# A change to a kernel

A Trainium2 kernel in Tile. Each change is traced through the code before it is run; then its result is given, and at the end why.

## The inputs

From the reference program:

~~~python
kernel_name = 'mk_adj_resnorm_d2_adj_512_93d0dd'
def setup_inputs(seed: int = 0):
    np.random.seed(seed)
    _w = jnp.asarray
    def _rec_inputs():
        import jax
        import jax.numpy as jnp
        _gk = jax.random.key(seed)
        x = -0.0002928 + 1 * jax.random.normal(jax.random.fold_in(_gk, 1), (4096, 512), jnp.float32)
        _a = jax.random.bernoulli(jax.random.fold_in(_gk, 2), 0.00390625, (4096, 4096))
        _a = jnp.logical_or(_a, jnp.swapaxes(_a, -1, -2))
        _a = jnp.logical_or(_a, jnp.eye(4096, dtype=bool))
        _af = _a.astype(jnp.float32)
        _af = _af * jax.random.uniform(jax.random.fold_in(_gk, 3), (4096, 4096), jnp.float32, 0.05, 5.41998)
        adj = _af
        return x, adj
    x, adj = _rec_inputs()
    def _L0_gnn_setup():
        import jax, jax.numpy as jnp
        import numpy as np
        N = 8192
        D = 512
        EPS = 1e-12
        key = jax.random.key(seed)
        k1, k2 = jax.random.split(key)
        cur = jax.random.normal(k1, (N, D), dtype=jnp.float32)
        incidence_m = jax.random.normal(k2, (N, N), dtype=jnp.float32)
        return {'cur': cur, 'incidence_m': incidence_m}
    _L0_gnn_all = _L0_gnn_setup()
    _L0_gnn_in = {k: v for k, v in _L0_gnn_all.items() if k in ()}
    del _L0_gnn_all
    def _L1_gnn_setup():
        import jax, jax.numpy as jnp
        import numpy as np
        N = 4096
        D_IN = 512
        D_OUT = 512
        key = jax.random.key(seed)
        k1, k2, k3 = jax.random.split(key, 3)
        X = jax.random.normal(k1, (N, D_IN), dtype=jnp.float32)
        A = jax.random.uniform(k2, (N, N), dtype=jnp.float32)
        W = jax.random.normal(k3, (D_OUT, D_IN), dtype=jnp.float32) * (1.0 / np.sqrt(D_IN))
        return {'X': X, 'A': A, 'W': W}
    _L1_gnn_all = _L1_gnn_setup()
    _L1_gnn_in = {k: v for k, v in _L1_gnn_all.items() if k in ('W', )}
    del _L1_gnn_all
    return {
        "x": x,
        "adj": adj,
        "L1_gnn_W": _L1_gnn_in["W"],
    }
~~~

## The kernel

This version passes the check below.

~~~python
from contextlib import ExitStack
import concourse.bass as bass
import concourse.tile as tile
from concourse import mybir
from concourse._compat import with_exitstack
from concourse.masks import make_identity
F32 = mybir.dt.float32
BF16 = mybir.dt.bfloat16
AF = mybir.ActivationFunctionType
ALU = mybir.AluOpType
P = 128
LN_EPS = 1e-5
EPS = 1e-12
A12, A11, A22, A21 = range(4)
B11, B21, B22, T1, T2, T3, T4 = range(7)
S3, S1, S2, S4 = range(4)
@with_exitstack
def tile_adj_resnorm_d2(
    ctx: ExitStack,
    tc: tile.TileContext,
    x: bass.AP,
    adj: bass.AP,
    adj_q: bass.AP,
    adj_r: bass.AP,
    diag: bass.AP,
    w_t: bass.AP,
    out: bass.AP,
):
    nc = tc.nc
    N, D = x.shape
    H = D // 2
    NB = N // P
    NP = NB // 2
    ND = D // P
    CK = 4
    NC = NP // CK
    CW = CK * P
    W = H + 2
    NAT = 512
    NT = N // NAT
    NQ = NB // 4
    SW = 512
    NS = NQ * P // SW
    SB = SW // P
    ctx.enter_context(tc.manual_schedule())
    const = ctx.enter_context(tc.tile_pool(name="const", bufs=1))
    small = ctx.enter_context(tc.tile_pool(name="small", bufs=4))
    psum = ctx.enter_context(tc.tile_pool(name="psum", bufs=1, space=bass.MemoryType.PSUM))
    dram = ctx.enter_context(tc.tile_pool(name="dram", bufs=1, space=bass.MemoryType.DRAM))
    ring = ctx.enter_context(tc.tile_pool(name="ring", bufs=3))
    work = ctx.enter_context(tc.tile_pool(name="work", bufs=2))
    rows = ctx.enter_context(tc.tile_pool(name="rows", bufs=1))
    def bank(m):
        return psum.tile([P, D], F32, tag=f"q{m}", name=f"q{m}")
    def spare():
        return bank(7)
    def row_tile(tag, bufs, shape=(P, D)):
        return rows.tile(list(shape), F32, tag=tag, name=tag, bufs=bufs)
    ident = const.tile([P, P], F32, name="ident")
    make_identity(nc, ident)
    eps_t = const.tile([P, 1], F32, name="eps_t")
    nc.gpsimd.memset(eps_t, LN_EPS)
    tiny = const.tile([P, 1], F32, name="tiny")
    nc.gpsimd.memset(tiny, -(2.0 ** -63))
    half_n = const.tile([P, 1], F32, name="half_n")
    nc.gpsimd.memset(half_n, N / 2)
    nc.scalar.activation(small.tile([P, 1], F32, name="sd"), eps_t, AF.Sqrt)
    dscale = const.tile([P, NB], F32, name="dscale")
    nscale = const.tile([P, NB], F32, name="nscale")
    nc.gpsimd.dma_start(out=dscale, in_=diag)
    x1_rows = [dram.tile([P, D], F32, name=f"x1_{b}") for b in range(NB)]
    outer_b = {k: [dram.tile([7, 2, P, 4, P], F32, name=f"ob{k}_{g}") for g in range(NQ // 2)] for k in (2, 3)}
    outer_1 = [dram.tile([NQ // CK, 2 * CK, P, 4, SW], F32, name=f"oa{s}") for s in range(NS)]
    outer_2 = {(s, kk, m): dram.tile([P, 4, SW], F32, name=f"oa{s}_{kk}_{m}")
               for s in range(NS) for kk in range(NQ) for m in (S2, S4)}
    def outer_sums(t, b11, b12, b21, b22):
        nc.vector.tensor_sub(t[:, 0, :], b11, b12)
        nc.vector.tensor_sub(t[:, 2, :], b22, b12)
        rest_of_sums(t, b21, b22)
    def rest_of_sums(t, b21, b22):
        nc.vector.scalar_tensor_tensor(t[:, 1, :], t[:, 0, :], -1.0, b22, op0=ALU.mult, op1=ALU.subtract)
        nc.vector.tensor_add(t[:, 3, :], b21, t[:, 1, :])
    def in_outer(k, j, ops):
        kk, half = j % NQ, j // NQ
        ap = outer_b[k][kk // 2][ops, kk % 2, :, 2 * half:2 * half + 2, :]
        return ap.rearrange("o p q d -> p o (q d)")
    def split(y):
        return y.rearrange("p (o d) -> p o d", o=2)
    def statistics(parts):
        st = small.tile([P, 2, 6], F32, name="st")
        for i, y in enumerate(parts):
            nc.vector.bn_stats(st[:, i, :], y)
        mv = small.tile([P, 2], F32, name="mv")
        nc.vector.bn_aggr(mv, st[:, 0:len(parts), :])
        sd = small.tile([P, 1], F32, name="sd")
        nc.scalar.activation(sd, mv[:, 1:2], AF.Sqrt, bias=eps_t)
        return mv, sd
    def normalise(y, mv, sd):
        rs = small.tile([P, 1], F32, name="rs")
        nc.vector.reciprocal(rs, sd)
        nb = small.tile([P, 1], F32, name="nb")
        nc.vector.scalar_tensor_tensor(nb, mv[:, 0:1], -1.0, rs, op0=ALU.mult, op1=ALU.mult)
        nc.scalar.activation(y, y, AF.Identity, scale=rs, bias=nb)
    def add_up(s, a):
        w = a.shape[2]
        nc.vector.tensor_add(s[:, S3:S1 + 1, :], a[:, A11:A22 + 1, :],
                             a[:, A21, :].unsqueeze(1).to_broadcast([P, 2, w]))
        nc.vector.tensor_add(s[:, S2, :], a[:, A11, :], s[:, S1, :])
        nc.vector.tensor_add(s[:, S4, :], a[:, A12, :], s[:, S2, :])
    def add_identity(pair):
        nc.vector.tensor_add(pair, pair, ident.unsqueeze(1).to_broadcast([P, 2, P]))
    TAIL = 3
    LA = 2
    ORDER = {2: (4, 5, 1, 6, 7, 2, 3), 3: (2, 3, 5, 1, 6, 7, 4)}
    OPERAND = {1: B11, 2: B21, 3: B22, 4: T4, 5: T1, 6: T2, 7: T3}
    QUARTER = {1: A11, 2: A12, 4: A22}
    RAISES = {1: A11, 2: A12, 6: A11, 3: A12}
    EARLY = NQ // 2
    DONE = {(2, 7): 1, (2, 3): 0, (3, 6): 0, (3, 4): 1}
    steps = [(k, s, p, kk) for k in (2, 3) for s in range(NS) for p in ORDER[k] for kk in range(NQ)]
    groups = [st[:3] + (st[3] // 2,) for st in steps[::2]]
    pools = {}
    completed = set()
    resident, loaded, ready, raw_b, sums_b = {}, {}, {}, {}, {}
    made = {"a": 0, "s": 0, "load": 0, "load_b": 0}
    going = []
    queue, pairs, later, deferred, raises = [], [], [], [], []
    def fresh():
        i = made["a"]
        made["a"] += 1
        turn = pools["turn"]
        return turn[i % len(turn)].tile([P, 4, SW], F32, tag="a", name="a")
    def load(n):
        k, s, p, kk = steps[n]
        if (k == 2 and p in (3, 6) and kk < EARLY):
            return
        a = fresh() if k == 3 or p != 5 else None
        if p in (5, 7):
            if a is None:
                a = resident[kk] = pools["resident"].tile([P, 4, SW], F32, name=f"r{kk}")
            nc.sync.dma_start(out=a, in_=outer_1[s][kk // CK, (S1 if p == 5 else S3) * CK + kk % CK])
        elif k == 3 and p in (3, 6):
            nc.sync.dma_start(out=a, in_=outer_2[s, kk, S2 if p == 6 else S4])
        else:
            nc.sync.dma_start(out=a, in_=adj_r[s, RAISES.get(p, A22), kk])
        loaded[n] = a
    def complete(n):
        k, s, p, kk = steps[n]
        a = loaded.get(n)
        if a is not None and n not in completed and kk // SB == s and (p in (1, 4) or (k == 2 and p == 6)):
            add_identity(a[:, A11:A22 + 1, (kk % SB) * P:(kk % SB + 1) * P])
        completed.add(n)
    def prepare(n):
        k, s, p, kk = steps[n]
        for i in range(n, len(steps) if n == len(steps) - TAIL else n + 1):
            complete(i)
        a = loaded.pop(n, None)
        r = resident[kk] if k == 2 and p != 4 and p != 7 else None
        if k == 2 and p in (3, 6):
            if a is not None:
                nc.vector.tensor_add(r, r, a)
            nc.gpsimd.dma_start(out=outer_2[s, kk, S2 if p == 6 else S4], in_=r)
            a = r
        i = made["s"]
        made["s"] += 1
        sm = (work, pools["work"], work)[i % 3].tile([P, 4, SW], F32, tag="s", name="s")
        add_up(sm, a)
        if k == 2 and p in (1, 2) and kk < EARLY:
            raises.append(lambda: nc.vector.tensor_add(r, r, a))
        ready[n] = a, sm
    def load_b(g):
        k, s, p, i = groups[g]
        t = pools["tops"].tile([P, 2, 4, P], F32, name="tr", bufs=3)
        nc.sync.dma_start(out=t, in_=outer_b[k][i][OPERAND[p]].rearrange("t p q d -> p t q d"))
        raw_b[g] = t
    def sum_b(g):
        b = raw_b[g]
        t = pools["tops"].tile([P, 2, 4, P], F32, name="ts", bufs=2)
        nc.vector.tensor_sub(t[:, :, 0:2, :], b[:, :, 0:4:3, :], b[:, :, 1:2, :].to_broadcast([P, 2, 2, P]))
        nc.vector.scalar_tensor_tensor(t[:, :, 2, :], t[:, :, 0, :], -1.0, b[:, :, 3, :], op0=ALU.mult, op1=ALU.subtract)
        nc.vector.tensor_add(t[:, :, 3, :], b[:, :, 2, :], t[:, :, 2, :])
        sums_b[g] = t
    def factors(n):
        kk = steps[n][3]
        a, sm = ready.pop(n)
        b, t = (y[n // 2][:, kk % 2] for y in (raw_b, sums_b))
        return (
            (a[:, A11, :], b[:, 0, :]), (a[:, A12, :], b[:, 2, :]), (sm[:, S2, :], t[:, 2, :]),
            (sm[:, S1, :], t[:, 0, :]), (sm[:, S3, :], t[:, 1, :]), (sm[:, S4, :], b[:, 3, :]),
            (a[:, A22, :], t[:, 3, :]),
        )
    def multiply2(n, acc, between):
        kk = steps[n][3]
        for m, (right, left) in enumerate(factors(n)):
            if m in between:
                between[m]()
            nc.tensor.matmul(acc[m], left, right, start=(kk == 0), stop=(kk == NQ - 1))
    def load_up_to(n):
        while made["load"] <= min(n, len(steps) - 1):
            load(made["load"])
            made["load"] += 1
    def load_b_up_to(g):
        while made["load_b"] <= min(g, len(groups) - 1):
            load_b(made["load_b"])
            made["load_b"] += 1
    scope = ExitStack()
    feats_pools = [scope.enter_context(tc.tile_pool(name=f"feats{g}", bufs=1)) for g in range(NP // 2)]
    w1_pool = scope.enter_context(tc.tile_pool(name="w1", bufs=2))
    pools["turn"], pools["work"] = [ring] * 2, work
    ones_b = w1_pool.tile([P, P], BF16, name="ones_b", bufs=1)
    nc.gpsimd.memset(ones_b, 1.0)
    ones_f = w1_pool.tile([P, P], F32, name="ones_f", bufs=1)
    nc.gpsimd.memset(ones_f, 1.0)
    chunks, sums, slots, counts, scale, natural = {}, {}, {}, {}, {}, {}
    xr = {}
    mask = w1_pool.tile([P, 2, CW], F32, name="mask", bufs=1)
    def load_chunk(n):
        a = ring.tile([P, 4, CW], F32, tag="a", name="a")
        nc.sync.dma_start(out=a, in_=adj_q[n // NC, n % NC])
        chunks[n] = a
    def load_x(kk):
        s = slots[kk]
        lo, hi = x[kk * P:(kk + 1) * P, :], x[(kk + NP) * P:(kk + NP + 1) * P, :]
        nc.sync.dma_start(out=s[:, B11:T4 + 1:T4, 0:H], in_=split(lo))
        nc.sync.dma_start(out=s[:, B21:B22 + 1, 0:H], in_=split(hi))
    def build(g):
        s = feats[g][:, :, :, 0:H]
        nc.vector.tensor_sub(s[:, :, T1:T3 + 1:2, :], s[:, :, B11:B22 + 1:2, :],
                             s[:, :, T4:T4 + 1, :].to_broadcast([P, 2, 2, H]))
        nc.vector.scalar_tensor_tensor(s[:, :, T2, :], s[:, :, T1, :], -1.0, s[:, :, B22, :], op0=ALU.mult, op1=ALU.subtract)
    def build_last(g):
        s = feats[g][:, :, :, 0:H]
        nc.vector.tensor_add(s[:, :, T4, :], s[:, :, B21, :], s[:, :, T2, :])
    def signs(y, a, accum=None):
        nc.scalar.activation(y, a, AF.Sign, bias=tiny, scale=2.0 ** 64, accum_out=accum)
    def to_scale(n, total):
        nc.scalar.activation(n, total, AF.Sqrt, bias=half_n, scale=0.5)
    def count_half(h, c, ps):
        m = w1_pool.tile([P, 2, CW], F32, name="sr", bufs=2).bitcast(BF16)[:, :, 0:CW]
        signs(m, chunks[c][:, 2 * h:2 * h + 2, :])
        for z in range(2):
            nc.tensor.matmul(ps, ones_b, m[:, z, :], start=(c + z == 0), stop=(c == NC - 1 and z == 1))
    def idle_products(times):
        for _ in range(times):
            nc.tensor.matmul(bank(2), ones_b, idle, start=True, stop=True)
    def scale_half(h, ps):
        n = scale[0][:, h, :]
        nc.vector.tensor_reduce(n, ps.rearrange("p (b i) -> p i b", i=P), axis=mybir.AxisListType.X, op=ALU.add)
        to_scale(n, n)
        nc.vector.tensor_scalar(n, n, EPS, None, op0=ALU.max)
        nc.vector.reciprocal(n, n)
    tiles = iter([(j, h, t) for j in range(1, NP) for h in range(2) for t in range(NT)])
    waiting = []
    def load_natural():
        key = next(tiles, None)
        if key is None:
            return
        j, h, t = key
        b = j + h * NP
        nat = w1_pool.tile([P, NAT], F32, tag="nat", name="nat", bufs=5)
        nc.sync.dma_start(out=nat, in_=adj[b * P:(b + 1) * P, t * NAT:(t + 1) * NAT])
        waiting.append((key, nat))
    def count(times):
        for _ in range(times):
            if not waiting:
                return
            (j, h, t), nat = waiting.pop(0)
            if j not in counts:
                counts[j] = w1_pool.tile([P, 2, NT], F32, name="cnt")
            signs(nat, nat, counts[j][:, h, t:t + 1])
            load_natural()
    def spread(j, part):
        if part == 0:
            n = w1_pool.tile([P, 2], F32, name="n", bufs=2)
            nc.vector.tensor_reduce(n, counts.pop(j), axis=mybir.AxisListType.X, op=ALU.add)
            to_scale(n, n)
            scale[j] = n
        elif part == 1:
            n = scale.pop(j)
            nc.vector.tensor_scalar(n, n, EPS, None, op0=ALU.max)
            nc.vector.reciprocal(n, n)
            d = w1_pool.tile([P, 2, P], F32, name="d", bufs=1)
            for h in range(2):
                nc.vector.tensor_scalar(d[:, h, :], ident, n[:, h:h + 1], None, op0=ALU.mult)
            scale[j] = d
        elif part == 3:
            n = scale.pop(j)
            nc.vector.tensor_scalar(n, n, EPS, None, op0=ALU.max)
            nc.vector.reciprocal(n, n)
            row = dram.tile([P, 2], F32, name=f"sc{j}")
            nc.gpsimd.dma_start(out=row, in_=n)
            s = w1_pool.tile([P, P, 2], F32, name="sc")
            nc.gpsimd.dma_start(out=s.rearrange("p i h -> p (i h)"), in_=row.rearrange("i h -> (i h)").partition_broadcast(P))
            scale[j] = s.rearrange("p i h -> p h i")
        else:
            d = scale.pop(j)
            ps = spare()
            nc.tensor.matmul(ps[:, 0:2 * P], ones_f, d.rearrange("p h i -> p (h i)"), start=True, stop=True)
            scale[j] = w1_pool.tile([P, 2, P], F32, name="sc")
            nc.scalar.copy(scale[j].rearrange("p h i -> p (h i)"), ps[:, 0:2 * P])
    def raw_sums(n, between=None):
        j, c = divmod(n, NC)
        a, sr = chunks[n], w1_pool.tile([P, 2, CW], F32, name="sr", bufs=2)
        nc.vector.tensor_add(sr, a[:, A11:A22 + 1, :], a[:, A21, :].unsqueeze(1).to_broadcast([P, 2, CW]))
        if j // CK == c:
            add_identity(sr[:, :, (j % CK) * P:(j % CK + 1) * P])
        if between is not None:
            between()
        q = ((A11, A12), (A21, A22))[j // NQ][c * CK // NQ]
        i0 = j % SB * P
        dst = outer_1[j % NQ // SB][c % (NQ // CK), :, :, q, i0:i0 + P].rearrange("k p i -> p k i")
        nc.gpsimd.dma_start(out=dst, in_=sr.rearrange("p m (k i) -> p (m k) i", i=P))
    def masks(n, h, cols):
        y, z, s = mask[:, :, cols], chunks[n][:, 2 * h:2 * h + 2, cols], scale[n // NC][:, h, :]
        if cols == slice(0, CW):
            parts = [[v.rearrange("p q (b i) -> p (q b) i", i=P) for v in (y, z)]]
        else:
            parts = [[v[:, q, :].rearrange("p (b i) -> p b i", i=P) for v in (y, z)] for q in range(2)]
        for m, v in parts:
            nc.vector.scalar_tensor_tensor(m, v, 0.0, s.unsqueeze(1).to_broadcast(list(v.shape)),
                                           op0=ALU.is_gt, op1=ALU.mult)
        return y, z
    def to_inc(n, h):
        y, z = masks(n, h, slice(0, CW))
        nc.vector.tensor_add(z, z, y)
    def upper_inc(c, cols):
        y, z = masks(c, 0, cols)
        nc.vector.tensor_add(inc11[:, c, cols], z[:, A11, :], y[:, A11, :])
        nc.vector.tensor_add(z[:, A12, :], z[:, A12, :], y[:, A12, :])
    def prepare1(n, between=None):
        if n not in early:
            raw_sums(n, between)
        sums[n] = work.tile([P, 4, CW], F32, tag="s", name="s")
        for h in range(2):
            to_inc(n, h)
        add_up(sums[n], chunks[n])
    def multiply1(n, acc, then=None):
        c = n % NC
        a, s = chunks.pop(n), sums.pop(n)
        for i in range(CK):
            kk = c * CK + i
            b = slots[kk]
            cols = slice(i * P, (i + 1) * P)
            if then is not None and i == CK - 1:
                then()
            for m, (left, right, w) in enumerate((
                (a[:, A11, cols], B11, W), (a[:, A12, cols], B21, W), (s[:, S2, cols], T2, H),
                (s[:, S1, cols], T1, W), (s[:, S3, cols], T3, H), (s[:, S4, cols], B22, H),
                (a[:, A22, cols], T4, H),
            )):
                nc.tensor.matmul(acc[m][:, 0:w], left, b[:, right, 0:w], start=(kk == 0), stop=(kk == NP - 1))
    def multiply_plain(h, c, acc, then={}):
        a = chunks[c]
        for i in range(CK):
            kk = c * CK + i
            cols = slice(i * P, (i + 1) * P)
            if i in then:
                then[i]()
            k1, k2 = (a[:, A21, cols], a[:, A22, cols]) if h else (inc11[:, c, cols], a[:, A12, cols])
            for left, ops in ((k1, (B11, T4)), (k2, (B21, B22))):
                for y, op, w in zip(acc, ops, (W, H)):
                    nc.tensor.matmul(y[:, 0:w], left, slots[kk][:, op, 0:w], start=(kk == 0 and left is k1),
                                     stop=(kk == NP - 1 and left is k2))
    def take(h, acc):
        y = row_tile("z", 2)
        nc.scalar.copy(y[:, 0:H], acc[0][:, 0:H])
        nc.scalar.copy(y[:, H:D], acc[1][:, 0:H])
        nc.scalar.copy(deg0[:, h:h + 1], acc[0][:, H:H + 1])
        return y
    def combine(acc):
        q1, q2, q6, q5, q7, q3, q4 = acc
        top, low = row_tile("z", 2), row_tile("z", 2)
        p1, p5 = row_tile("p1", 1)[:, 0:W], row_tile("p5", 1)[:, 0:W]
        u2, u3 = row_tile("u2", 1)[:, 0:H], row_tile("u3", 1)[:, 0:H]
        deg = small.tile([P, 2], F32, name="deg", bufs=2)
        nc.scalar.copy(p1, q1[:, 0:W])
        nc.vector.tensor_add(top[:, 0:H], q2[:, 0:H], p1[:, 0:H])
        nc.vector.tensor_add(deg[:, 0:1], q2[:, H:H + 1], p1[:, H:H + 1])
        nc.vector.tensor_add(u2, q6[:, 0:H], p1[:, 0:H])
        nc.scalar.copy(p5, q5[:, 0:W])
        nc.vector.tensor_add(u3, q7[:, 0:H], u2)
        nc.vector.tensor_add(u2, u2, p5[:, 0:H])
        nc.vector.tensor_add(top[:, H:D], q3[:, 0:H], u2)
        nc.vector.tensor_sub(low[:, 0:H], q4[:, 0:H], u3)
        nc.vector.scalar_tensor_tensor(low[:, H:D], u3, -1.0, p5[:, 0:H], op0=ALU.mult, op1=ALU.subtract)
        nc.vector.tensor_copy(deg[:, 1:2], p5[:, H:H + 1])
        return top, low, deg
    def load_rows(j):
        for h in range(2):
            b = j + h * NP
            xr[h] = row_tile("y", 2)
            nc.gpsimd.dma_start(out=xr[h], in_=x[b * P:(b + 1) * P, :])
    def layer0(j, C):
        rd = small.tile([P, 2], F32, name="rd", bufs=2)
        nc.vector.reciprocal(rd, C[2])
        stats = []
        for h in range(2):
            y = C[h]
            nc.vector.scalar_tensor_tensor(y, y, rd[:, h:h + 1], xr.pop(h), op0=ALU.mult, op1=ALU.add)
            stats.append(statistics([y]))
        for h in range(2):
            normalise(C[h], *stats[h])
            nc.gpsimd.dma_start(out=x1_rows[j + h * NP], in_=C[h])
    def operands(j, C):
        top, low, _ = C
        t = row_tile("t", 1, (P, 4, H))
        outer_sums(t, top[:, 0:H], top[:, H:D], low[:, 0:H], low[:, H:D])
        nc.gpsimd.dma_start(out=in_outer(2, j, slice(B11, B11 + 1)), in_=top[:, 0:H].unsqueeze(1))
        nc.gpsimd.dma_start(out=in_outer(2, j, slice(B21, B22 + 1)), in_=split(low))
        nc.gpsimd.dma_start(out=in_outer(2, j, slice(T1, T4 + 1)), in_=t)
    feats = [pool.tile([P, 2, 7, W], F32, name=f"b{g}") for g, pool in enumerate(feats_pools)]
    for kk in range(NP):
        slots[kk] = feats[kk // 2][:, kk % 2]
    for n in range(NC):
        chunks[n] = ring.tile([P, 4, CW], F32, tag="a", name="a") if n < NC - 1 else \
            work.tile([P, 4, CW], F32, tag="s", name="s")
    inc11 = work.tile([P, 4, CW], F32, tag="s", name="s")
    scale[0] = w1_pool.tile([P, 2, P], F32, name="sc")
    deg0 = small.tile([P, 2], F32, name="deg", bufs=2)
    def load_half(h, c):
        nc.sync.dma_start(out=chunks[c][:, 2 * h:2 * h + 2, :], in_=adj_q[0, c][:, 2 * h:2 * h + 2, :])
    for c in range(NC):
        load_half(0, c)
    ps = spare()
    nc.gpsimd.memset(feats[-1][:, 1, T2, 0:H], 1.0)
    idle = feats[-1][:, 1, T2, 0:H].bitcast(BF16)
    for c in range(NC):
        count_half(0, c, ps)
        idle_products((0, 3, 0, 8)[c])
    for kk in range(10):
        load_x(kk)
    for c in range(NC):
        load_half(1, c)
    for kk in range(10, NP):
        load_x(kk)
    for s in feats:
        nc.gpsimd.memset(s[:, :, B11:B21 + 1, H:W], 1.0)
        nc.gpsimd.memset(s[:, :, T1, H:W], 1.0)
    for _ in range(5):
        load_natural()
    top, low = [bank(0), bank(1)], [bank(6), bank(5)]
    scale_half(0, ps)
    upper_inc(0, slice(0, P))
    upper_inc(0, slice(P, CW))
    upper_inc(1, slice(0, CW))
    multiply_plain(0, 0, top)
    build(0)
    upper_inc(2, slice(0, CW))
    multiply_plain(0, 1, top)
    build(1)
    build(2)
    upper_inc(3, slice(0, CW))
    ps = spare()
    multiply_plain(0, 2, top, {i: lambda i=i: [count_half(1, c, ps) for c in (i, i + 1)] for i in (0, 2)})
    build(3)
    scale_half(1, ps)
    count(16)
    raw_sums(0)
    to_inc(0, 1)
    build(4)
    multiply_plain(0, 3, top)
    top = take(0, top)
    build(5)
    raw_sums(1)
    to_inc(1, 1)
    multiply_plain(1, 0, low)
    load_chunk(NC)
    build(6)
    build_last(0)
    raw_sums(2)
    to_inc(2, 1)
    spread(1, 0)
    build_last(1)
    spread(1, 1)
    multiply_plain(1, 1, low)
    load_chunk(NC + 1)
    spread(1, 2)
    count(4)
    raw_sums(3)
    to_inc(3, 1)
    build_last(2)
    build(7)
    early = {NC}
    raw_sums(NC)
    multiply_plain(1, 2, low)
    build_last(3)
    prepare1(NC)
    build_last(4)
    multiply_plain(1, 3, low)
    C = top, take(1, low), deg0
    load_rows(0)
    for n in range(NC, NP * NC):
        j, c = divmod(n, NC)
        if c == 0:
            if j > 1:
                C = combine(acc)
            acc = [bank(m) for m in range(7)]
        if n + 2 >= NP * NC:
            load_up_to(n + 2 - NP * NC)
        else:
            load_chunk(n + 2)
        scales = j < NP - 1 and c == (2 if j == 1 else 1)
        if scales:
            spread(j + 1, 0)
        if n + 1 < NP * NC:
            prepare1(n + 1, between=(lambda: spread(j + 1, 1 if j == 1 else 3)) if scales else None)
        else:
            prepare(0)
        if n == NC:
            for g in range(5, NP // 2):
                build_last(g)
        multiply1(n, acc, (lambda: spread(j + 1, 2)) if scales and j == 1 else None)
        count(((6, 6, 4, 6) if j == 1 else (6, 0, 4, 6))[c])
        if j == 1 and c == 1:
            nc.vector.tensor_scalar(dscale, dscale, 1.0, None, op0=ALU.add)
            nc.scalar.activation(dscale, dscale, AF.Sqrt)
            nc.vector.reciprocal(dscale, dscale)
            nc.gpsimd.tensor_scalar(nscale, dscale, -1.0, None, op0=ALU.mult)
        if c == 1:
            layer0(j - 1, C)
        elif c == 2:
            operands(j - 1, C)
        if c == 3:
            load_rows(j)
    scope.close()
    pools["tops"] = ctx.enter_context(tc.tile_pool(name="tops", bufs=1))
    ringx = ctx.enter_context(tc.tile_pool(name="ringx", bufs=1))
    pools["work"] = ctx.enter_context(tc.tile_pool(name="workx", bufs=1))
    accs = ctx.enter_context(tc.tile_pool(name="accs", bufs=1))
    quarters = [[accs.tile([P, 4, SW], F32, name=f"c{h}{f}") for f in range(2)] for h in range(2)]
    C_of = {2: quarters, 3: quarters[::-1]}
    wt = accs.tile([P, 7, 2, H], F32, name="wt")
    pools["turn"] = [ring, ring, ringx, ring]
    scope = ExitStack()
    pools["resident"] = scope.enter_context(tc.tile_pool(name="resident", bufs=1))
    late = {}
    def inner(acc, put):
        q1, q2, q6, q5, q7, q3, q4 = acc
        p1, p5, u2, u3 = (row_tile(t, 1) for t in ("p1", "p5", "u2", "u3"))
        nc.scalar.copy(p1, q1)
        put(0, lambda o: nc.vector.tensor_add(o, q2, p1))
        nc.vector.tensor_add(u2, q6, p1)
        nc.scalar.copy(p5, q5)
        nc.vector.tensor_add(u3, q7, u2)
        nc.vector.tensor_add(u2, u2, p5)
        put(1, lambda o: nc.vector.tensor_add(o, q3, u2))
        put(2, lambda o: nc.vector.tensor_sub(o, q4, u3))
        put(3, lambda o: nc.vector.scalar_tensor_tensor(o, u3, -1.0, p5, op0=ALU.mult, op1=ALU.subtract))
    def add(o, y):
        nc.vector.tensor_add(o, o, y)
    def less(o, y, z):
        nc.vector.scalar_tensor_tensor(o, y, -1.0, z, op0=ALU.mult, op1=ALU.subtract)
    def outer(k, p, acc):
        (c11, c12), (c21, c22) = C_of[k]
        def into(dst):
            inner(acc, lambda i, op: op(dst[:, i, :]))
        def by_way(then):
            def put(i, op):
                y = row_tile("y", 2)
                op(y)
                then(i, y)
            inner(acc, put)
        if k == 2:
            if p in (4, 5, 1):
                into({4: c21, 5: c22, 1: c11}[p])
            elif p == 6:
                into(c12)
                deferred.extend((lambda: add(c12, c11), lambda: nc.vector.tensor_sub(c21, c21, c12),
                                 lambda: add(c12, c22)))
            elif p == 7:
                into(c22)
                deferred.extend((lambda: nc.vector.tensor_sub(c21, c21, c22), lambda: less(c22, c22, c12)))
            else:
                dst = {2: c11, 3: c12}[p]
                by_way(lambda i, y: add(dst[:, i, :], y))
        else:
            if p in (2, 3):
                into({2: c11, 3: c12}[p])
            elif p == 5:
                into(c22)
                deferred.append(lambda: add(c12, c22))
            elif p == 1:
                into(c21)
                deferred.append(lambda: add(c11, c21))
            elif p == 6:
                by_way(lambda i, y: add(c21[:, i, :], y))
                deferred.append(lambda: add(c12, c21))
            elif p == 7:
                by_way(lambda i, y: add(c21[:, i, :], y))
                deferred.append(lambda: less(c22, c22, c21))
            else:
                by_way(lambda i, y: nc.vector.tensor_sub(c21[:, i, :], y, c21[:, i, :]))
    def blocks(h, s):
        return [(r * NQ + s * SB + n, r, slice(n * P, (n + 1) * P)) for n in range(SB) for r in range(2)]
    def project(h, s, n, first):
        cols = slice(n * P, (n + 1) * P)
        a11, a12, a21, a22 = (C_of[2][h][f][:, 2 * r:2 * r + 2, cols] for r in range(2) for f in range(2))
        if first:
            pools["places"] = [t[:, i * H:(i + 1) * H] for t in (row_tile(t, 1) for t in ("p1", "p5", "u2", "u3")) for i in range(2)]
        places = [pools["places"][i] for i in (range(7) if first else (7, 1, 0, 6, 3, 2, 4))]
        q = []
        def product(left, right):
            def now():
                ps = spare()[:, 0:H]
                for e in range(2):
                    nc.tensor.matmul(ps, left[:, e, :], wt[:, right, e, :], start=(e == 0), stop=(e == 1))
                q.append(places[len(q)])
                nc.scalar.copy(q[-1], ps)
            return now
        def sums():
            s1, s2, s3, s4 = (y[:, 2 * i:2 * i + 2, :] for y in (row_tile("y", 2, (P, 4, P)) for _ in range(2)) for i in range(2))
            nc.gpsimd.tensor_add(s1, a21, a22)
            nc.gpsimd.tensor_add(s2, a11, s1)
            nc.gpsimd.tensor_add(s3, a11, a21)
            nc.gpsimd.tensor_add(s4, a12, s2)
            return s1, s2, s3, s4
        if first:
            yield {1: product(a11, B11), 3: product(a12, B21), 5: product(a22, T4)}
            s1, s2, s3, s4 = sums()
            yield
            yield {1: product(s2, T2), 3: product(s3, T3), 5: product(s1, T1)}
            yield
            yield {1: product(s4, B22)}
        else:
            yield {4: product(a11, B11)}
            s1, s2, s3, s4 = sums()
            yield
            yield {1: product(a12, B21), 3: product(a22, T4), 5: product(s2, T2)}
            yield
            yield {1: product(s3, T3), 3: product(s1, T1), 5: product(s4, B22)}
        q1, q2, q4, q6, q7, q5, q3 = q
        z = [row_tile("z", 2) for _ in range(2)]
        nc.vector.tensor_add(z[0][:, 0:H], q2, q1)
        nc.vector.tensor_add(q6, q6, q1)
        nc.vector.tensor_add(q7, q7, q6)
        nc.vector.tensor_add(q6, q6, q5)
        nc.vector.tensor_add(z[0][:, H:D], q3, q6)
        nc.vector.tensor_sub(z[1][:, 0:H], q4, q7)
        nc.vector.scalar_tensor_tensor(z[1][:, H:D], q7, -1.0, q5, op0=ALU.mult, op1=ALU.subtract)
        t = row_tile("t", 1, (P, 4, H))
        for r in range(2):
            nc.vector.tensor_sub(t[:, 2 * r, :], z[r][:, 0:H], z[r][:, H:D])
        for r in range(2):
            leave_operands(h, r * NQ + s * SB + n, z[r], t[:, 2 * r, :], t[:, 2 * r + 1, :])
        yield
    def leave_operands(h, j, z, t, m):
        b = j + h * NP
        def scaled(o, y, by=dscale):
            nc.scalar.activation(o, y, AF.Copy, scale=by[:, b:b + 1])
        def put(op, y, **how):
            nc.gpsimd.dma_start(out=in_outer(3, j, slice(op, op + 1)), in_=y.unsqueeze(1), **how)
        first, second = z[:, 0:H], z[:, H:D]
        if h:
            scaled(m, second, nscale)
            scaled(z, z)
            scaled(t, t)
            nc.gpsimd.dma_start(out=in_outer(3, j, slice(B21, B22 + 1)), in_=split(z))
            put(T2, m)
            put(T3, second)
            put(T4, t)
        else:
            scaled(m, t, nscale)
            scaled(t, t)
            scaled(first, first)
            scaled(second, second, nscale)
            put(B11, first)
            put(T1, t)
            put(T2, m, accum_op=ALU.add)
            put(T3, second, accum_op=ALU.add)
            put(T4, m, accum_op=ALU.add)
    def turn_back(ps, at, h, r, cols, fs):
        for i, d in enumerate(2 * f + e for f in fs for e in range(2)):
            nc.tensor.transpose(ps[:, at + i * P:at + (i + 1) * P], C_of[3][h][d // 2][:, 2 * r + d % 2, cols], ident)
    def rectify(o, ps, b):
        nc.scalar.activation(o, ps, AF.Relu, scale=dscale[:, b:b + 1])
    def fetch(kind, h, *items):
        for j, _, _ in items:
            b = j + h * NP
            if b not in late:
                own = kind is layer1_first
                late[b] = late["pool"].tile([P, D], F32, tag=f"y{b}" if own else "y", name="y", bufs=1 if own else 3)
                nc.gpsimd.dma_start(out=late[b], in_=x1_rows[b])
    def layer1(h, item):
        j, r, cols = item
        b = j + h * NP
        y = late.pop(b)
        o = late["pool"].tile([P, D], F32, name="o", bufs=4)
        ps = spare()
        turn_back(ps, 0, h, r, cols, (0, 1))
        rectify(o, ps, b)
        def rest():
            add(o, y)
            mv, sd = statistics([o])
            normalise(o, mv, sd)
            nc.gpsimd.dma_start(out=out[b * P:(b + 1) * P, :], in_=o)
        later.append(rest)
    def layer1_first(h, *items):
        ps = spare()
        for i, (j, r, cols) in enumerate(items):
            turn_back(ps, i * H, h, r, cols, (1,))
        for i, (j, r, cols) in enumerate(items):
            b = j + h * NP
            o = late["pool"].tile([P, D], F32, name=f"o{b}")
            st = late["pool"].tile([P, 2, 6], F32, name=f"st{b}")
            rectify(o[:, H:D], ps[:, i * H:(i + 1) * H], b)
            y, late[b] = late[b], (late[b], o, st)
            nc.gpsimd.tensor_add(o[:, H:D], o[:, H:D], y[:, H:D])
        def rest():
            for j, _, _ in items:
                _, o, st = late[j + h * NP]
                nc.vector.bn_stats(st[:, 1, :], o[:, H:D])
        later.append(rest)
    def finish(h, items, acc):
        c21 = C_of[3][h][0]
        q1, q2, q6, q5, q7, q3, q4 = range(7)
        p1, p5, u2, u3 = (row_tile(t, 1) for t in ("p1", "p5", "u2", "u3"))
        w2 = row_tile("t", 1, (P, 4, H))[:, 0:2, :].rearrange("p a d -> p (a d)")
        tail = [(steps[n][3], factors(n)) for n in range(len(steps) - TAIL, len(steps))]
        stats = {}
        def multiply(m):
            for kk, f in tail:
                right, left = f[m]
                nc.tensor.matmul(acc[m], left, right, start=False, stop=(kk == NQ - 1))
        def put(i, op):
            y = row_tile("y", 2)
            op(y)
            nc.vector.tensor_sub(c21[:, i, :], y, c21[:, i, :])
        def turn(t):
            j, r, cols = items[t]
            b = j + h * NP
            ps = bank((t + 7) % 8)
            turn_back(ps, 0, h, r, cols, (0,))
            y, o, _ = late[b]
            rectify(o[:, 0:H], ps[:, 0:H], b)
            nc.gpsimd.tensor_add(o[:, 0:H], o[:, 0:H], y[:, 0:H])
        def measure(t):
            b = items[t][0] + h * NP
            _, o, st = late[b]
            nc.vector.bn_stats(st[:, 0, :], o[:, 0:H])
            mv = late["pool"].tile([P, 2], F32, name=f"mv{b}")
            nc.vector.bn_aggr(mv, st)
            sd = late["pool"].tile([P, 1], F32, name=f"sd{b}")
            nc.scalar.activation(sd, mv[:, 1:2], AF.Sqrt, bias=eps_t)
            stats[b] = mv, sd
        def leave(t, by_act):
            b = items[t][0] + h * NP
            o, (mv, sd) = late[b][1], stats[b]
            if by_act:
                normalise(o, mv, sd)
            else:
                nc.vector.reciprocal(sd, sd)
                nc.vector.tensor_scalar(o, o, mv[:, 0:1], sd, op0=ALU.subtract, op1=ALU.mult)
            nc.sync.dma_start(out=out[b * P:(b + 1) * P, :], in_=o)
        multiply(q1)
        nc.scalar.copy(p1, acc[q1])
        multiply(q2)
        put(0, lambda o: nc.vector.tensor_add(o, acc[q2], p1))
        multiply(q6)
        nc.vector.tensor_add(u2, acc[q6], p1)
        multiply(q5)
        nc.scalar.copy(p5, acc[q5])
        nc.vector.tensor_add(w2, u2, p5)
        multiply(q3)
        put(1, lambda o: nc.vector.tensor_add(o, acc[q3], w2))
        multiply(q7)
        for t in range(4):
            turn(t)
        nc.vector.tensor_add(u3, acc[q7], u2)
        put(3, lambda o: nc.vector.scalar_tensor_tensor(o, u3, -1.0, p5, op0=ALU.mult, op1=ALU.subtract))
        multiply(q4)
        measure(0)
        measure(1)
        put(2, lambda o: nc.vector.tensor_sub(o, acc[q4], u3))
        for t in range(4, 8):
            turn(t)
        measure(2)
        measure(3)
        leave(0, True)
        leave(1, False)
        leave(2, True)
        measure(4)
        leave(3, False)
        measure(5)
        leave(4, True)
        measure(6)
        leave(5, True)
        measure(7)
        leave(6, True)
        leave(7, False)
    def take_up(item):
        kind, args = item
        fetch(kind, *args)
        kind(*args)
    load_b_up_to(0)
    load_up_to(2)
    load_b_up_to(2)
    sum_b(0)
    C = combine(acc)
    prepare(1)
    PF = 1
    for n, (k, s, p, kk) in enumerate(steps):
        if kk == 0:
            acc = [bank(m) for m in range(7)]
        load_up_to(n + LA + PF)
        if n + LA < len(steps):
            prepare(n + LA)
        if n % 2 == 0 and n // 2 + 1 < len(groups):
            sum_b(n // 2 + 1)
        end = n >= len(steps) - NQ
        items = [queue.pop(0) for _ in range(min(len(queue), 2 if end else 1))] if 1 <= kk <= (6 if end else 5) else []
        held = later[:]
        later.clear()
        while deferred:
            deferred.pop(0)()
            if not pairs:
                break
        between = {3: lambda: take_up(items.pop(0))} if len(items) > 1 else {}
        if kk in (2, 4) and pairs:
            going.append(project(*pairs.pop(0), kk == 2))
        for pair in going:
            between.update(next(pair))
        if n < len(steps) - TAIL:
            multiply2(n, acc, between)
        if n == 0:
            layer0(NP - 1, C)
        elif n == 1:
            operands(NP - 1, C)
            parts = w_t.rearrange("(f e p) (o d) -> f o p e d", e=2, p=P, o=2)
            for op, (f, o) in {B11: (0, 0), T4: (0, 1), B21: (1, 0), B22: (1, 1)}.items():
                nc.gpsimd.dma_start(out=wt[:, op], in_=parts[f, o])
        elif n == 4:
            outer_sums(wt[:, T1:T4 + 1], wt[:, B11], wt[:, T4], wt[:, B21], wt[:, B22])
        if n % 2 == 1:
            load_b_up_to(n // 2 + 3)
        for item in items:
            take_up(item)
        for rest in held:
            rest()
        for pair in going[::-1]:
            next(pair)
        if kk in (4, 6):
            del going[:1]
        if 1 <= kk <= (6 if end else 5):
            for kind, args in queue[:2]:
                fetch(kind, *args)
        if kk == NQ - 1 and n + 1 < len(steps):
            outer(k, p, acc)
            if (k, p) in DONE:
                h = DONE[k, p]
                if k == 2:
                    pairs.extend((h, s, i) for i in range(SB))
                else:
                    queue.extend((layer1, (h, b)) for b in blocks(h, s))
            if n == len(steps) - 1 - NQ:
                last = sorted(blocks(1, s), key=lambda b: b[1])
                queue.extend((layer1_first, (1, *last[i:i + 2])) for i in range(0, len(last), 2))
            for kind, args in queue[:2]:
                fetch(kind, *args)
        while raises:
            raises.pop(0)()
        if n + 1 == len(steps) // 2:
            scope.close()
            ring3 = ctx.enter_context(tc.tile_pool(name="ring3", bufs=2))
            late["pool"] = ctx.enter_context(tc.tile_pool(name="late", bufs=1))
            i = made["a"] % 4
            pools["turn"] = [ring3] * 2 + pools["turn"][i:] + pools["turn"][:i]
            made["a"] = 0
            PF = 3
    while later:
        later.pop(0)()
    assert not queue
    finish(1, last, acc)
def kernel(**inputs):
    import numpy as np
    import concourse.bacc as bacc
    from concourse.bass_utils import run_bass_kernel_spmd
    adj = np.ascontiguousarray(inputs["adj"])
    n = adj.shape[0]
    q = adj.reshape(2, n // 256, 128, 2, n // 1024, 4, 128)
    q = q.transpose(1, 4, 6, 0, 3, 5, 2).reshape(n // 256, n // 1024, 128, 4, 4 * 128)
    r = adj.reshape(2, 2, n // 2048, 512, 2, 2, n // 512, 128)
    r = r.transpose(2, 0, 4, 6, 7, 1, 5, 3).reshape(n // 2048, 4, n // 512, 128, 4, 512)
    order = [1, 0, 3, 2]
    arrays = {
        "x": np.ascontiguousarray(inputs["x"]),
        "adj": adj,
        "adj_q": np.ascontiguousarray(q[:, :, :, order, :]),
        "adj_r": np.ascontiguousarray(r[:, order][:, :, :, :, order, :]),
        "diag": np.ascontiguousarray(np.diagonal(adj).reshape(n // 128, 128).T),
        "w_t": np.ascontiguousarray(np.asarray(inputs["L1_gnn_W"]).T),
    }
    nc = bacc.Bacc("TRN2", target_bir_lowering=False, num_devices=1)
    args = [nc.dram_tensor(n, a.shape, mybir.dt.from_np(a.dtype), kind="ExternalInput").ap() for n, a in arrays.items()]
    out = nc.dram_tensor("out", arrays["x"].shape, F32, kind="ExternalOutput").ap()
    with tile.TileContext(nc) as tc:
        tile_adj_resnorm_d2(tc, *args, out)
    r = run_bass_kernel_spmd(nc, [arrays], core_ids=[0])
    return r.results[0]["out"]
~~~

## The check

Each version is built for the chip and then run in the instruction-level simulator with its race detector on. The run must end, and the outputs must be finite and agree with the reference within bounds. A version can fail by a data race, a semaphore race, a deadlock, NaN or inf, wrong values, a read of memory that it has not written, or a refusal by the build. The simulator fills memory that was never written with NaN and refuses most reads of bytes that still belong to an earlier tile. Tile gives a tile its slot at its first write; tiles of one tag take their slots in the order in which the code first writes them, while other ready work may be reordered; a deadlock over slots is found when the kernel is built.

## Change 1, to the kernel above

~~~diff
--- before.py
+++ after.py
@@ -211,7 +211,7 @@
     nc.gpsimd.memset(ones_b, 1.0)
     ones_f = w1_pool.tile([P, P], F32, name="ones_f", bufs=1)
     nc.gpsimd.memset(ones_f, 1.0)
-    chunks, sums, slots, counts, scale, natural = {}, {}, {}, {}, {}, {}
+    chunks, sums, slots, counts, totals, degrees, scale = {}, {}, {}, {}, {}, {}, {}
     xr = {}
     mask = w1_pool.tile([P, 2, CW], F32, name="mask", bufs=1)
     def load_chunk(n):
@@ -240,6 +240,7 @@
         signs(m, chunks[c][:, 2 * h:2 * h + 2, :])
         for z in range(2):
             nc.tensor.matmul(ps, ones_b, m[:, z, :], start=(c + z == 0), stop=(c == NC - 1 and z == 1))
+        return m
     def idle_products(times):
         for _ in range(times):
             nc.tensor.matmul(bank(2), ones_b, idle, start=True, stop=True)
@@ -267,6 +268,8 @@
             (j, h, t), nat = waiting.pop(0)
             if j not in counts:
                 counts[j] = w1_pool.tile([P, 2, NT], F32, name="cnt")
+                totals[j] = w1_pool.tile([P, 2, NT], F32, name="tot")
+            nc.scalar.activation(nat, nat, AF.Copy, accum_out=totals[j][:, h, t:t + 1])
             signs(nat, nat, counts[j][:, h, t:t + 1])
             load_natural()
     def spread(j, part):
@@ -274,6 +277,9 @@
             n = w1_pool.tile([P, 2], F32, name="n", bufs=2)
             nc.vector.tensor_reduce(n, counts.pop(j), axis=mybir.AxisListType.X, op=ALU.add)
             to_scale(n, n)
+            deg = degrees[j] = w1_pool.tile([P, 2], F32, name="deg", bufs=3)
+            nc.vector.tensor_reduce(deg, totals.pop(j), axis=mybir.AxisListType.X, op=ALU.add)
+            nc.vector.tensor_add(deg, deg, n)
             scale[j] = n
         elif part == 1:
             n = scale.pop(j)
@@ -343,12 +349,11 @@
             cols = slice(i * P, (i + 1) * P)
             if then is not None and i == CK - 1:
                 then()
-            for m, (left, right, w) in enumerate((
-                (a[:, A11, cols], B11, W), (a[:, A12, cols], B21, W), (s[:, S2, cols], T2, H),
-                (s[:, S1, cols], T1, W), (s[:, S3, cols], T3, H), (s[:, S4, cols], B22, H),
-                (a[:, A22, cols], T4, H),
+            for m, (left, right) in enumerate((
+                (a[:, A11, cols], B11), (a[:, A12, cols], B21), (s[:, S2, cols], T2), (s[:, S1, cols], T1),
+                (s[:, S3, cols], T3), (s[:, S4, cols], B22), (a[:, A22, cols], T4),
             )):
-                nc.tensor.matmul(acc[m][:, 0:w], left, b[:, right, 0:w], start=(kk == 0), stop=(kk == NP - 1))
+                nc.tensor.matmul(acc[m][:, 0:H], left, b[:, right, 0:H], start=(kk == 0), stop=(kk == NP - 1))
     def multiply_plain(h, c, acc, then={}):
         a = chunks[c]
         for i in range(CK):
@@ -365,26 +370,22 @@
         y = row_tile("z", 2)
         nc.scalar.copy(y[:, 0:H], acc[0][:, 0:H])
         nc.scalar.copy(y[:, H:D], acc[1][:, 0:H])
-        nc.scalar.copy(deg0[:, h:h + 1], acc[0][:, H:H + 1])
+        nc.scalar.copy(degrees[0][:, h:h + 1], acc[0][:, H:H + 1])
         return y
     def combine(acc):
         q1, q2, q6, q5, q7, q3, q4 = acc
         top, low = row_tile("z", 2), row_tile("z", 2)
-        p1, p5 = row_tile("p1", 1)[:, 0:W], row_tile("p5", 1)[:, 0:W]
-        u2, u3 = row_tile("u2", 1)[:, 0:H], row_tile("u3", 1)[:, 0:H]
-        deg = small.tile([P, 2], F32, name="deg", bufs=2)
-        nc.scalar.copy(p1, q1[:, 0:W])
-        nc.vector.tensor_add(top[:, 0:H], q2[:, 0:H], p1[:, 0:H])
-        nc.vector.tensor_add(deg[:, 0:1], q2[:, H:H + 1], p1[:, H:H + 1])
-        nc.vector.tensor_add(u2, q6[:, 0:H], p1[:, 0:H])
-        nc.scalar.copy(p5, q5[:, 0:W])
+        p1, p5, u2, u3 = (row_tile(t, 1)[:, 0:H] for t in ("p1", "p5", "u2", "u3"))
+        nc.scalar.copy(p1, q1[:, 0:H])
+        nc.vector.tensor_add(top[:, 0:H], q2[:, 0:H], p1)
+        nc.vector.tensor_add(u2, q6[:, 0:H], p1)
+        nc.scalar.copy(p5, q5[:, 0:H])
         nc.vector.tensor_add(u3, q7[:, 0:H], u2)
-        nc.vector.tensor_add(u2, u2, p5[:, 0:H])
+        nc.vector.tensor_add(u2, u2, p5)
         nc.vector.tensor_add(top[:, H:D], q3[:, 0:H], u2)
         nc.vector.tensor_sub(low[:, 0:H], q4[:, 0:H], u3)
-        nc.vector.scalar_tensor_tensor(low[:, H:D], u3, -1.0, p5[:, 0:H], op0=ALU.mult, op1=ALU.subtract)
-        nc.vector.tensor_copy(deg[:, 1:2], p5[:, H:H + 1])
-        return top, low, deg
+        nc.vector.scalar_tensor_tensor(low[:, H:D], u3, -1.0, p5, op0=ALU.mult, op1=ALU.subtract)
+        return top, low
     def load_rows(j):
         for h in range(2):
             b = j + h * NP
@@ -392,7 +393,7 @@
             nc.gpsimd.dma_start(out=xr[h], in_=x[b * P:(b + 1) * P, :])
     def layer0(j, C):
         rd = small.tile([P, 2], F32, name="rd", bufs=2)
-        nc.vector.reciprocal(rd, C[2])
+        nc.vector.reciprocal(rd, degrees.pop(j))
         stats = []
         for h in range(2):
             y = C[h]
@@ -402,7 +403,7 @@
             normalise(C[h], *stats[h])
             nc.gpsimd.dma_start(out=x1_rows[j + h * NP], in_=C[h])
     def operands(j, C):
-        top, low, _ = C
+        top, low = C
         t = row_tile("t", 1, (P, 4, H))
         outer_sums(t, top[:, 0:H], top[:, H:D], low[:, 0:H], low[:, H:D])
         nc.gpsimd.dma_start(out=in_outer(2, j, slice(B11, B11 + 1)), in_=top[:, 0:H].unsqueeze(1))
@@ -416,7 +417,7 @@
             work.tile([P, 4, CW], F32, tag="s", name="s")
     inc11 = work.tile([P, 4, CW], F32, tag="s", name="s")
     scale[0] = w1_pool.tile([P, 2, P], F32, name="sc")
-    deg0 = small.tile([P, 2], F32, name="deg", bufs=2)
+    degrees[0] = w1_pool.tile([P, 2], F32, name="deg", bufs=3)
     def load_half(h, c):
         nc.sync.dma_start(out=chunks[c][:, 2 * h:2 * h + 2, :], in_=adj_q[0, c][:, 2 * h:2 * h + 2, :])
     for c in range(NC):
@@ -425,8 +426,10 @@
     nc.gpsimd.memset(feats[-1][:, 1, T2, 0:H], 1.0)
     idle = feats[-1][:, 1, T2, 0:H].bitcast(BF16)
     for c in range(NC):
-        count_half(0, c, ps)
+        m = count_half(0, c, ps)
+        first_signs = m if c == 0 else first_signs
         idle_products((0, 3, 0, 8)[c])
+    nc.gpsimd.tensor_copy(out=slots[0][:, B11, 0:1], in_=first_signs[:, 0, 0:1])
     for kk in range(10):
         load_x(kk)
     for c in range(NC):
@@ -435,7 +438,6 @@
         load_x(kk)
     for s in feats:
         nc.gpsimd.memset(s[:, :, B11:B21 + 1, H:W], 1.0)
-        nc.gpsimd.memset(s[:, :, T1, H:W], 1.0)
     for _ in range(5):
         load_natural()
     top, low = [bank(0), bank(1)], [bank(6), bank(5)]
@@ -487,7 +489,7 @@
     prepare1(NC)
     build_last(4)
     multiply_plain(1, 3, low)
-    C = top, take(1, low), deg0
+    C = top, take(1, low)
     load_rows(0)
     for n in range(NC, NP * NC):
         j, c = divmod(n, NC)
@@ -510,7 +512,7 @@
             for g in range(5, NP // 2):
                 build_last(g)
         multiply1(n, acc, (lambda: spread(j + 1, 2)) if scales and j == 1 else None)
-        count(((6, 6, 4, 6) if j == 1 else (6, 0, 4, 6))[c])
+        count(((6, 6, 5, 6) if j == 1 else (5, 4, 5, 2))[c])
         if j == 1 and c == 1:
             nc.vector.tensor_scalar(dscale, dscale, 1.0, None, op0=ALU.add)
             nc.scalar.activation(dscale, dscale, AF.Sqrt)
@@ -830,7 +832,7 @@
                 nc.gpsimd.dma_start(out=wt[:, op], in_=parts[f, o])
         elif n == 4:
             outer_sums(wt[:, T1:T4 + 1], wt[:, B11], wt[:, T4], wt[:, B21], wt[:, B22])
-        if n % 2 == 1:
+        if n % 2 == 1 and n > 1:
             load_b_up_to(n // 2 + 3)
         for item in items:
             take_up(item)
~~~

### Trace

1. The diff, hunk by hunk.
- Dictionaries: `totals`, `degrees` added, unused `natural` dropped.
- `count_half` returns `m`, a bf16 view of a tile of tag "sr" (`w1_pool`, `bufs=2`).
- `count`: new tile "tot" `[P, 2, NT]`; a Copy activation in place on `nat` with `accum_out` before `signs`.
- `spread` part 0: new "deg" tile in `w1_pool` (`bufs=3`) = row sum + `n`.
- `multiply1`: all seven products have width H, in banks q0..q6.
- `take` writes `degrees[0]`; `combine` drops the degree column; `layer0` pops `degrees[j]`; `operands` and `C` become pairs.
- `degrees[0]` moves from `small` to `w1_pool`.
- First loop keeps `first_signs` (the `m` of c = 0); after the loop GpSimd copies one column of it into `slots[0][:, B11, 0:1]`.
- The memset of `T1, H:W` is removed.
- `count` schedule changes; `load_b_up_to` is skipped at n = 1.

2. Tag "sr" in the first loop. NC = 16 // 4 = 4. `count_half` makes `w1_pool.tile(..., name="sr", bufs=2)` four times: m0, m1, m2, m3. Each is first written by `signs(m, ...)` on ScalarE, in code order, and read by two matmuls into `ps`.
- m0 takes slot 0, m1 slot 1.
- In the passing code m0's last reader is its second matmul, so m2 gets slot 0 after it.
- After the change m0 has one more reader, `nc.gpsimd.tensor_copy(out=slots[0][:, B11, 0:1], in_=first_signs[:, 0, 0:1])`, written after the loop. m0 keeps slot 0 until that copy ends.

3. Does the longer life of m0 close a cycle? m1 is released after its two matmuls at c = 1, so m2 can take slot 1, and m3 can take slot 1 after m2's matmuls, even if m0 is held throughout. The copy itself needs m0 written and a slot for `feats[0]`, which is alone in pool feats0. On GpSimd the instructions ahead of it are memsets, the identity and the `dscale` DMA; none waits on m2 or m3. The memset of `feats[-1][:, 1, T2, 0:H]` feeds `idle_products`, and it precedes the copy. So the copy can run right after `signs` of m0 and nothing waits in a ring. The body of `tc.manual_schedule()` is not printed; from the printed lines two live tiles at a time fit `bufs=2`. The line `first_signs = m if c == 0 else first_signs` is legal Python, since c = 0 binds the name first.

4. The copy's operands. Source bf16 SBUF, destination fp32 SBUF, on GpSimd; no PSUM. m0 column `[:, 0, 0]` was written by `signs`. The destination is overwritten by `load_x(0)`: `s[:, B11:T4 + 1:T4, 0:H]` covers B11 column 0, and Tile orders the write after the write. The copy only delays that load; values are untouched.

5. The `count` schedule. Each j from 1 to 15 needs 2 × NT = 16 tiles before `spread(j, 0)` pops `counts[j]` and `totals[j]`.
- Before the loop: `count(16)` completes j = 1, `spread(1, 0)` follows, `count(4)` gives total 20.
- j = 1: c = 0 → 26, c = 1 → 32; `spread(2, 0)` at c = 2 needs 32. Then 5 → 37, 6 → 43.
- j = 2: c = 0 → 48; `spread(3, 0)` at c = 1 needs 48. Then 52, 57, 59.
- j = 3: c = 0 → 64, needed 64. Each j adds 5 + 4 + 5 + 2 = 16.
- j = 14: c = 0 → 240, all tiles; `spread(15, 0)` at c = 1. Later calls return on empty `waiting`.
Every pop meets a full tile; "tot" and "cnt" have at most two live tiles, with `bufs=2`.

6. Values of the degree. The Copy activation leaves `nat` as it is and puts the row sum of 512 raw entries in `totals`; `signs` follows on the same engine and Tile orders the in-place pair. `to_scale` gives n = sqrt(0.5·Σsign + N/2) = sqrt(count of positives). The old degree was the row sum of `z + mask`, where the mask is 1/n on positives: total + count/sqrt(count) = total + n. `nc.vector.tensor_add(deg, deg, n)` reads `n` before the later `reciprocal(n, n)` in part 1 or 3. The formula agrees. In `adj_q` index 2 (row in block) is the free axis, so the PSUM partition of each product is the row, the same layout as `nat` rows. h = 0 is block j, h = 1 block j + NP, as in `layer0`.

7. Removed memset of `T1, H:W`. `multiply1` now reads only `0:H`. `multiply_plain` reads width W only for `ops[0]`, B11 or B21, whose `H:W` memset stays. `build` works on `0:H`. No remaining read reaches the T1 tail.

8. Slots of "deg", `bufs=3`. First writes in code order: `degrees[0]` by `take(0, top)`, `degrees[1]` at `spread(1, 0)`. `degrees[0]` is read at j = 1, c = 1; `degrees[2]` is written at j = 1, c = 2. For j ≥ 2 at c = 1, `degrees[j+1]` is written while `degrees[j]` and `degrees[j-1]` live; `layer0(j - 1, C)` frees the last later in that trip. Three live, three slots.

9. The last degree crosses a pool boundary. `degrees[15]` is written at j = 14, c = 1 into `w1_pool`, which was entered in `scope`. Its reader is `layer0(NP - 1, C)` at `if n == 0:` in the second loop, after `scope.close()`. The old code was safe here: `deg` came from `small`, which lives to the end, and was made by the `combine(acc)` after the close. Now `nc.vector.reciprocal(rd, degrees.pop(j))` reads a tile of a closed pool. After the close, `tops`, `ringx`, `workx`, `accs` and `resident` are opened; `accs` alone holds 4 × 8 KiB + 14 KiB and `resident` 8 × 8 KiB per partition, so they must reuse the space of the feats pools (8 × 14448 B) and `w1`.

10. What happens to that read? No printed line closes it. Whether the builder refuses an access to a tile of a closed pool, extends its life, or lets it through is not printed, and the Trainium skill does not say. Three roads follow.
- The builder refuses at tracing: a build failure.
- The release of the `w1` tile depends on all accessors, so new tiles over those bytes wait for the `reciprocal`. In code order `load_b_up_to(2)`, `load_up_to(2)`, `sum_b(0)` into "ts", `prepare(1)`, `prepare(2)` into `workx` and `sum_b(1)` come before it. `sum_b(0)` is a VectorE write into `tops`, ahead of the `reciprocal` on the same in-order queue; if the new pools wait for all of `w1`, that is a cycle found at build.
- The read goes through: bytes taken by a new tile are then another tile's data, or, if nothing has landed on those 8 bytes yet, the value is still right.

11. Does the skipped `load_b_up_to` at n = 1 starve a group? Groups 0..2 are loaded before the loop; n = 3 loads up to group 4; `sum_b(3)` runs at n = 4. Group 3 arrives in time, and its operands from `operands(NP - 1, C)` matter only for kk = 7, which is group 3, loaded after them. With "tr" `bufs=3`, group 3 needs group 0 freed (n = 1) and group 4 needs group 1 freed (n = 3, `multiply2` precedes the load). It fits.

12. Weighing. Slots of "sr", counts, values and the removed memset all close on printed lines. The open fault is `degrees[15]`, read after `scope.close()` ended its pool, on every schedule. It is visible while the kernel is traced, before any simulation, so a refusal by the build is forecast first; a slot deadlock or a read of reassigned bytes ranks behind, and a pass needs the builder to tolerate the late read.

Verdict before the run: the build refuses it (chance of passing: 12 in 100).

### Result

The version passed the check. It also gave the right result on a Trainium2 chip.

## Why change 1 passed

A near version deadlocked:

~~~text
DeadlockException: Deadlock detected!
Tile deg_1068 (needed by I-1069, InstTensorReduce from kernel.py::281) is waiting for a slot of tag 'deg' (without tag= or offset=, a tile's tag is its name) of pool 'w1' (bufs=2); all of that tag's slots are held by deg_545, deg_833.
Tile nat_1207 (needed by I-1208, InstDMACopy from kernel.py::262) is waiting for a slot of tag 'nat' (without tag= or offset=, a tile's tag is its name) of pool 'w1' (bufs=5); all of that tag's slots are held by nat_1061, nat_1120, nat_1126, nat_1130, nat_1134.
If the tiles on a line above must be live at the same time, raise bufs= for their tag or give some of them another tag.
[cut]
~~~

From that version to this one:

~~~diff
--- before.py
+++ after.py
@@ -278,5 +278,5 @@
             nc.vector.tensor_reduce(n, counts.pop(j), axis=mybir.AxisListType.X, op=ALU.add)
             to_scale(n, n)
-            deg = degrees[j] = w1_pool.tile([P, 2], F32, name="deg", bufs=2)
+            deg = degrees[j] = w1_pool.tile([P, 2], F32, name="deg", bufs=3)
             nc.vector.tensor_reduce(deg, totals.pop(j), axis=mybir.AxisListType.X, op=ALU.add)
             nc.vector.tensor_add(deg, deg, n)
@@ -418,5 +418,5 @@
     inc11 = work.tile([P, 4, CW], F32, tag="s", name="s")
     scale[0] = w1_pool.tile([P, 2, P], F32, name="sc")
-    degrees[0] = w1_pool.tile([P, 2], F32, name="deg", bufs=2)
+    degrees[0] = w1_pool.tile([P, 2], F32, name="deg", bufs=3)
     def load_half(h, c):
         nc.sync.dma_start(out=chunks[c][:, 2 * h:2 * h + 2, :], in_=adj_q[0, c][:, 2 * h:2 * h + 2, :])
@@ -513,5 +513,5 @@
                 build_last(g)
         multiply1(n, acc, (lambda: spread(j + 1, 2)) if scales and j == 1 else None)
-        count(((6, 6, 4, 6) if j == 1 else (5, 4, 5, 2))[c])
+        count(((6, 6, 5, 6) if j == 1 else (5, 4, 5, 2))[c])
         if j == 1 and c == 1:
             nc.vector.tensor_scalar(dscale, dscale, 1.0, None, op0=ALU.add)
~~~

The tightest place is tag "deg". At j = 2, c = 1, `spread(3, 0)` writes `degrees[3]` while `degrees[1]` and `degrees[2]` are unread. `degrees[1]` is freed only by `nc.vector.reciprocal(rd, degrees.pop(j))` in `layer0(j - 1, C)`, which stands later in that trip on the same engine. Three tiles are live, and `bufs=3` on both `name="deg"` lines holds them. The count comes from the code; the rule that live tiles of a tag must fit `bufs` comes from the message.

With `bufs=2` the near version stopped there: `deg_1068`, needed by the tensor reduce I-1069, found both slots held by `deg_545` and `deg_833`. These are likely `degrees[3]`, `degrees[1]` and `degrees[2]`. The "nat" line is likely a consequence, since the `count` calls behind the stall free no `nat` tile. In the original kernel `combine` made `deg` at c = 0 and `layer0` read it at c = 1, so two slots sufficed.

The third changed line mends another fault, which the message does not report. With `(6, 6, 4, 6)` the calls reach 42 tiles after j = 1 and 47 after j = 2, c = 0, while `spread(3, 0)` needs 48, so its reduces would read a column of `cnt` and of `tot` that was not yet written. With `(6, 6, 5, 6)` they reach 48.

The second risk, `degrees[15]` read after `scope.close()`, stands in the passing version. The build accepted it, the simulator reported no read of another tile's bytes, and the chip run gave the right result. Likely the tile keeps its bytes until its last reader; the pool's closing code is not printed.

The trace in hindsight. Step 8 closed the real risk: "Three live, three slots." The counts of steps 5, 9 and 11 recount correctly (240 tiles, 14448 B per feats pool, group 3 for kk = 7). Step 10 has a slip that does not bear on the verdict: by `(work, pools["work"], work)[i % 3]` it is `prepare(1)` that writes into `workx`, while `prepare(2)` writes into `work`.

The error is in step 12: "The open fault is `degrees[15]`, read after `scope.close()` ended its pool, on every schedule." Step 10 had admitted that what the builder does with such a read "is not printed", yet step 12 treated it as a fault and forecast a refusal. It assumed that closing a pool ends its tiles. No printed line refuses the read, and none writes a new tile over those 8 bytes per partition ahead of it in code order; step 9 showed only that later pools reuse the freed space. With every printed risk closed, the verdict rested on unknown builder behaviour and should have leaned to a pass, with that read named as the riskiest access.

To carry over. When a change makes a per-block value earlier than its reader, count the tiles of that tag live at each first write against `bufs`. In this case a tile read after `scope.close()` on its pool built and ran correctly, so such a read alone is no ground to forecast a refusal.
